# A change to a kernel

A Trainium2 kernel in raw Bass. Each change is traced through the code before it is run; then its result is given, and at the end why.

## The inputs

From the reference program:

~~~python
kernel_name = 'mk_gnn_resnorm_d2_gnn_r8_30dd6c'
~~~

The reference program's inputs, by name, type and shape:

~~~text
x: float32 [6250, 128]
src: int32 [106250]
dst: int32 [106250]
edge_attr_3: float32 [106250, 3]
edge_type_4: int32 [106250]
edge_weight: float32 [106250]
L0_gnn_W_up0: float32 [32, 32]
L0_gnn_W_up1: float32 [32, 32]
L0_gnn_mlp_w0: float32 [8, 64]
L0_gnn_mlp_b0: float32 [64]
L0_gnn_mlp_w1: float32 [64, 64]
L0_gnn_mlp_b1: float32 [64]
L0_gnn_mlp_w2: float32 [64, 128]
L0_gnn_mlp_b2: float32 [128]
L0_gnn_W_out0: float32 [64, 32]
L0_gnn_W_out1: float32 [64, 32]
L1_gnn_W1: float32 [4, 256, 128]
L1_gnn_b1: float32 [4, 128]
L1_gnn_W2: float32 [4, 128, 128]
L1_gnn_b2: float32 [4, 128]
L1_gnn_attn_w: float32 [4, 256]
L1_gnn_attn_b: float32 [4]
L1_gnn_w_ih: float32 [384, 128]
L1_gnn_w_hh: float32 [384, 128]
L1_gnn_b_ih: float32 [384]
L1_gnn_b_hh: float32 [384]
L1_gnn_ln_gamma: float32 [128]
L1_gnn_ln_beta: float32 [128]
~~~

## The kernel

This version passes the check below. Parts that the changes do not touch are left out, as marked.

~~~python
import concourse.bass as bass
from concourse import mybir
from concourse.alu_op_type import AluOpType as ALU
from contextlib import ExitStack
P = 128
N = 6250
E = 106250
H = 128
MUL = 32
NB = 8
T = 4
WIN = 32
TPS = 8
PPS = TPS // 2
SLOTS = 4
STEPS = -(-E // (P * TPS))
TILES = STEPS * TPS
LTILES = TILES + 2 * TPS
NT = -(-N // P)
NP = NT * P
NACC = NP + 16
NACC0 = NP + P
GRP = 7
NG = NT // GRP
PW = H + 1
# ... lines 26 to 28 left out
HALF = P * TPS // 2
# ... lines 30 to 35 left out
def spread(ap, at, n):
    ap = ap.unsqueeze(at)
    shape = list(ap.shape)
    shape[at] = n
    return ap.to_broadcast(shape)
# ... lines 41 to 49 left out
class Mem:
    def __init__(self, nc, ctx):
        self.nc, self.ctx = nc, ctx
    def sb(self, name, shape, dt=f32):
        return self.ctx.enter_context(self.nc.sbuf_tensor(name, shape, dt))
    def ps(self, name, shape, dt=f32):
        return self.ctx.enter_context(self.nc.psum_tensor(name, shape, dt))
# ... lines 57 to 60 left out
def build(nc, a, out):
    top = ExitStack()
    with top:
        m = Mem(nc, top)
        k = dict(
# ... lines 66 to 77 left out
        dram = dict(
            emb=nc.dram_tensor("emb_d", [STEPS + 3, 2 * NB, HALF], f32).ap(),
            node0=nc.dram_tensor("node0_d", [NP, H], f32).ap(),
            p_idx=nc.dram_tensor("p_idx_d", [P, LTILES], u32).ap(),
            q_idx=nc.dram_tensor("q_idx_d", [P, LTILES], u32).ap(),
            key_row=nc.dram_tensor("key_row_d", [STEPS + 2, TPS * P], bf16).ap(),
            x1=nc.dram_tensor("x1_d", [NP, H], f32).ap(),
            x1_t=nc.dram_tensor("x1_t_d", [P, NP], f32).ap(),
            p_tab=nc.dram_tensor("p_tab_d", [NP * T, PW], f32).ap(),
            q_tab=nc.dram_tensor("q_tab_d", [NACC * T, PW], f32).ap(),
        )
        later = update_weights(nc, m)
        with ExitStack() as until_edges1:
# ... lines 91 to 97 stand in the diff
        k["acc_s"] = m.sb("acc_s", [P, NACC])
        edges1(nc, k, dram)
        leftover1(nc, k, dram)
        update(nc, k, dram, later, out)
def layer0_weights(nc, m):
    return dict(
        w0=m.sb("w0", [2 * NB, P]), b0=m.sb("b0", [P, 1]),
        w1=m.sb("w1", [P, P]), b1=m.sb("b1", [P, 1]),
        w2=m.sb("w2", [P, 2 * P]),
        b2=m.sb("b2", [3, 4 * P], bf16), ones=m.sb("ones", [3, P], bf16),
        y=m.sb("y", [P, TILES, 3]),
        dloc=m.sb("dloc0", [P, LTILES]), left=m.sb("left0", [P, LTILES]),
    )
def between_weights(nc, m):
    return dict(
        out_a=m.sb("out_a", [P, MUL]), out_b=m.sb("out_b", [P, MUL]), att=m.sb("att", [P, 2, T]),
        att_b=m.sb("att_b", [P, T]), w_p=m.sb("w_p", [P, T, PW]), w_q=m.sb("w_q", [P, T, PW]),
        bias_q=m.sb("bias_q", [P, T, PW]),
# ... lines 116 to 122 stand in the diff
def load_later(e, a, w, sem):
    pairs = []
    for c in range(3):
        rows = slice(MUL * c, MUL * (c + 1))
        pairs += [(w["out_a"][rows, :], a["W_out1"][MUL:2 * MUL, :]), (w["out_b"][rows, :], a["W_out1"][0:MUL, :])]
    pairs += [(w["out_a"][3 * MUL:P, :], a["W_out0"][0:MUL, :]), (w["out_b"][3 * MUL:P, :], a["W_out0"][MUL:2 * MUL, :])]
    for part, tab in enumerate((w["w_p"], w["w_q"])):
        rows = slice(H * part, H * (part + 1))
# ... lines 131 to 140 stand in the diff
def split3(e, own, src, hi, mid, lo, rest):
    own.then(e.tensor_copy(hi, src))
    own.then(e.tensor_tensor(rest, src, hi, ALU.subtract))
    own.then(e.tensor_copy(mid, rest))
    own.then(e.tensor_tensor(rest, rest, mid, ALU.subtract))
    own.then(e.tensor_copy(lo, rest))
def prepare(nc, a, k, dram, w):
    with ExitStack() as ctx:
        m = Mem(nc, ctx)
# ... lines 150 to 157 left out
        spans = [slice(lo * HALF, hi * HALF) for lo, hi in ((0, SPC // 2), (SPC // 2, SPC))]
# ... lines 159 to 163 left out
        p_idx, q_idx = src_i[:].bitcast(u32), dst_i[:].bitcast(u32)
        n_hit, one = m.sb("n_hit", [P, 2]), m.sb("one", [P, 1])
        norm2 = m.sb("norm2", [P, TILES])
        rows, row = STEPS + 2, TPS * P
        dst_r, type_r = (acc[0:rows, n * row:(n + 1) * row] for n in range(2))
        start_r = acc[0:rows, 2 * row:2 * row + PPS]
        key_r = acc[0:rows, 2 * row + PPS:2 * row + PPS + row // 2].bitcast(bf16)
# ... lines 171 to 175 left out
        x_in = m.sb("x_in", [P, 2, GRP, H])
        x_t = m.sb("x_t", [P, GRP * P])
        tab = m.sb("tab", [P, GRP, H])
        ps_t = m.ps("ps_t", [P, 8, P])
        ps_m = m.ps("ps_m", [P, 8, P])
        ps_n = m.ps("ps_n", [1, 2])
# ... lines 182 to 184 left out
        clear_ok, up_clear, w_clear, gate = (m.sem(n) for n in ("clear_ok", "up_clear", "w_clear", "gate"))
# ... lines 186 to 190 left out
        with nc.Block() as block:
            @block.sync
            def _(e):
                for q in range(ECH):
                    e.dma_start(emb[NB * q:NB * q + NB, :],
                                a["length"][q:q + 1, :].to_broadcast([NB, cols])).then_inc(ld_len, 16)
                e.dma_start(dst_i[:], a["dst"]).then_inc(ld_edge, 16)
                e.dma_start(start_i[:], a["start"].to_broadcast([P, LTILES // 2])).then_inc(ld_edge, 16)
# ... lines 199 to 207 left out
                for half in range(2):
# ... lines 209 to 211 left out
                    e.dma_start(w["w2"][lo:hi, P * half:P * (half + 1)], a["mlp_w2"]).then_inc(ld_w, 16)
                    e.dma_start(w["b0"][lo:hi, :], a["mlp_b0"]).then_inc(ld_w, 16)
                    e.dma_start(w["b1"][lo:hi, :], a["mlp_b1"]).then_inc(ld_w, 16)
                e.dma_start(b2f[:], a["mlp_b2"].to_broadcast([3, P])).then_inc(ld_b2, 16)
# ... lines 216 to 224 left out
                for s in range(3):
                    e.dma_start(dram["emb"][STEPS + s], k["zero"][0:2 * NB, :]).then_inc(stored, 16)
                e.wait_ge(row_ok, 1)
                e.dma_start(dram["key_row"], key_r).then_inc(row_st, 16)
                e.wait_ge(idx_ok, 2)
                e.dma_start(dram["p_idx"], p_idx).then_inc(stored, 16)
                e.dma_start(dram["q_idx"], q_idx).then_inc(stored, 16)
                e.wait_ge(split_ok, 1)
                for r, part in enumerate((b2_hi, b2_mid, b2_lo)):
                    for tile in range(4):
                        e.dma_start(w["b2"][r:r + 1, P * tile:P * (tile + 1)], part[r:r + 1, :])\
# ... lines 236 to 240 left out
            def _(e):
# ... lines 242 to 246 left out
                def node_table(g):
# ... lines 248 to 253 left out
                    e.activation(tab[:], ps_m[:, 0:GRP, :], ACT.Copy, scale=float(MUL) ** -0.5)\
                        .then_inc(tab_ok, 1)
                node_table(0)
                with e.Fori(1, EARLY) as g:
                    node_table(g)
                e.wait_ge(g_own, 3)
                for n, span in enumerate(spans):
                    e.wait_ge(clip_ok, n + 1)
                    e.activation(emb[:, span], emb[:, span], ACT.Square, bias=centre[:], scale=float(NB - 1))\
                        .then_inc(s_own, 1)
                    e.wait_ge(s_own, n + 1)
                    e.activation(emb[:, span], emb[:, span], ACT.Exp, scale=-0.5).then_inc(exp_ok, 1)
                e.wait_ge(norm_ok, 1)
                e.activation(norm2[:], norm2[:], ACT.Sqrt).then_inc(root_ok, 1)
                with e.Fori(EARLY, NG) as g:
                    node_table(g)
            @block.gpsimd
            def _(e):
                own = Own(e, g_own)
                e.memset(w_up[:], 0.0).then_inc(up_clear, 1)
                own.then(e.memset(k["ident"][:], 0.0))
                own.then(e.affine_select(out=k["ident"][:], in_=k["ident"][:], compare_op=ALU.not_equal,
                                         fill=1.0, base=0, pattern=[[-1, P]], channel_multiplier=1))
                own.then(e.iota(centre_i[:], pattern=[[0, 1]], base=0, channel_multiplier=1))
                e.iota(k["part"][:], pattern=[[0, 1]], base=0, channel_multiplier=1,
                       allow_small_or_imprecise_dtypes=True)
                e.iota(k["iota"][:], pattern=[[1, T * P]], base=0, channel_multiplier=0,
                       allow_small_or_imprecise_dtypes=True)
# ... lines 282 to 287 stand in the diff
                def load(g, h):
                    e.dma_start(x_in[:, h], x_g[:, bass.ds(g * GRP, GRP), :]).then_inc(ld_x[h], 16)
                def load_again(g, h):
                    e.wait_ge(tr_ok, g - 1)
                    e.sem_inc(gate, 1)
                    load(g, h)
                def store(g):
                    e.wait_ge(tab_ok, g + 1)
                    e.sem_inc(gate, 1)
                    e.dma_start(node0_g[:, bass.ds(g * GRP, GRP), :], tab[:]).then_inc(tab_st, 16)
                for g in range(2):
                    load(g, g)
                with e.Fori(0, (NG - 3) // 2) as i:
# ... lines 301 to 308 left out
            def _(e):
# ... lines 310 to 312 left out
                own.then(e.tensor_scalar(centre[:], centre_i[:], -1.0, None, ALU.mult))
# ... lines 314 to 318 left out
                own.then(e.tensor_tensor(vec2, vec, vec, ALU.mult))
                e.tensor_reduce(norm2[:], vec2, AX.X, ALU.add).then_inc(norm_ok, 1)
# ... lines 321 to 325 left out
                own.then(e.tensor_tensor(dst_r.rearrange(by_pair, q=PPS), dst_r.bitcast(i32).rearrange(by_pair, q=PPS),
                                         spread(start_r.bitcast(i32), 2, 2 * P), ALU.subtract))
                e.scalar_tensor_tensor(key_r, dst_r, float(T), type_r.bitcast(i32), ALU.mult, ALU.add)\
# ... lines 329 to 331 left out
                pairs = "p (g t) -> p g t"
                own.did(e.scalar_tensor_tensor(p_idx, srcf[:], float(T), k["typef"][:], ALU.mult, ALU.add))
# ... lines 334 to 339 left out
                e.sem_inc(idx_ok, 2)
                for n, span in enumerate(spans):
                    e.wait_ge(exp_ok, n + 1)
                    e.scalar_tensor_tensor(emb[:, span], emb[:, span], float(NB) ** 0.5, mask[:, span],
                                           ALU.mult, ALU.mult).then_inc(emb_ok, 1)
# ... lines 345 to 353 left out
                e.sem_inc(hits_ok, 1)
# ... lines 355 to 361 left out
                e.sem_inc(split_ok, 1)
# ... lines 363 to 387 left out
def start_registers(e, tag):
    return [e.alloc_register(f"{tag}_start{p}") for p in range(PPS)]
def run_starts(e, k, j, regs):
    e.load(regs, k["start"][0:1, bass.ds(j * PPS, PPS)])
    return [e.snap(r, min_val=0, max_val=N) for r in regs]
def gather_loop(e, idx, idx_in, table, buf, landed, used, gate):
    slots = len(landed)
    with e.Fori(0, STEPS // slots) as i:
        for h in range(slots):
            e.wait_ge(idx_in[h], i * 16 + 16)
            e.sem_inc(gate, 1)
            e.wait_ge(used, i * slots + (h + 1))
            e.sem_inc(gate, 1)
            for t in range(TPS):
# ... lines 402 to 404 left out
                ).then_inc(landed[h], 16)
            e.wait_ge(landed[h], i * (16 * TPS) + 16 * TPS)
            e.sem_inc(gate, 1)
# ... lines 408 to 415 left out
        last = e.matmul(ps_w[:, 2 * t:2 * t + 2, :], h2[:, t * P:(t + 1) * P], w["w2"][:], start=False,
                        stop=t % 2 == 1)
# ... lines 418 to 442 left out
def edges0(nc, a, k, dram, w, later):
    with ExitStack() as ctx:
        m = Mem(nc, ctx)
        idx = m.sb("idx0", [P, SLOTS, TPS], u32)
# ... lines 447 to 453 left out
        ps_a = m.ps("ps_a", [P, 2, 4, P])
        idx_in, emb_in, landed = m.sems("idx_in", SLOTS), m.sems("emb_in", 2), m.sems("landed", SLOTS)
        used, gate, h1_mm, h1_ok, h2_mm, h2_ok, w_mm, half_ok, plain_ok, ws_ok, y_ok, own, sum_mm, acc_own = (
            m.sem(n) for n in ("used", "gate0", "h1_mm", "h1_ok", "h2_mm", "h2_ok", "w_mm", "half_ok", "plain_ok",
# ... lines 458 to 460 left out
        with nc.Block() as block:
            @block.sync
            def _(e):
                def load_idx(j, u):
                    e.dma_start(idx[:, u, :], src_v[:, bass.ds(j * TPS, TPS)]).then_inc(idx_in[u], 16)
# ... lines 466 to 474 left out
                with e.Fori(0, STEPS // SLOTS - 1) as i:
                    for u in range(SLOTS):
                        load_emb(i * SLOTS + u, u % 2)
                        e.wait_ge(landed[u], i * (16 * TPS) + 16 * TPS)
# ... lines 479 to 482 left out
                for h in range(2):
                    e.wait_ge(emb_in[h], 16 * (STEPS // 2 + 2 - h))
# ... lines 485 to 488 left out
            def _(e):
                def silu(out, ps, bias, mm, ok, value):
                    e.wait_ge(mm, value)
                    e.activation(out[:], ps[:], ACT.Silu, bias=bias[:]).then_inc(ok, 1)
# ... lines 493 to 509 left out
            def _(e):
# ... lines 511 to 530 left out
                e.sem_inc(acc_own, 2)
                e.sem_inc(plain_ok, 1)
                with e.Fori(0, STEPS // 2) as i:
                    for h in range(2):
                        e.wait_ge(half_ok, i * 2 + (h + 1))
                        e.wait_ge(acc_own, i * 2 + (h + 1))
# ... lines 537 to 543 left out
                        sums(h, 1).then_inc(sum_mm, 1)
            @block.vector
            def _(e):
# ... lines 547 to 551 left out
                def add(j, h):
                    e.load([reg], k["start"][0:1, bass.ds(j * PPS, 1)])
                    at = acc[:, :, bass.ds(e.snap(reg, min_val=0, max_val=N), P)]
                    e.wait_ge(sum_mm, j + 1)
                    e.wait_ge(acc_own, j + 2)
                    e.tensor_tensor(at, at, ps_a[:, h, 0:2, :], ALU.add).then_inc(acc_own, 1)
                def messages(i, u, before):
                    j, h = i * SLOTS + u, u % 2
                    wt, x, mine = tiles_of(ps_w[:, h]), tiles_of(gx[:, u]), msgs[h]
                    s, v, y = x[:, :, 0, :], x[:, :, 1:4, :], w["y"][:, bass.ds(j * TPS, TPS), :]
                    e.wait_ge(landed[u], i * (16 * TPS) + 16 * TPS)
                    e.wait_ge(w_mm, j + 1)
                    mine.ws_product(e, wt, s).then_inc(ws_ok, 1)
                    mine.w0_product(e, wt, s)
                    mine.vy_product(e, v, y).then_inc(own, 1)
                    mine.w2_product(e, wt, v).then_inc(half_ok, 1)
                    e.wait_ge(own, j * 3 + 1)
                    mine.dot_sum(e, 1).then_inc(own, 1)
                    e.wait_ge(half_ok, j + 1)
                    e.sem_inc(used, 1)
# ... lines 572 to 574 left out
                    mine.dot_sum(e, 2).then_inc(own, 1)
                    e.wait_ge(own, j * 3 + 3)
                    mine.w3_product(e, wt).then_inc(plain_ok, 1)
                    one_hot(j + 1, 1 - h)
                e.sem_inc(used, SLOTS)
# ... lines 580 to 586 left out
                e.wait_ge(acc_own, STEPS + 2)
class Turns:
    def __init__(self, turn, gate):
        self.turn, self.gate = turn, gate
    def length(self, plan):
        return sum(x[0] * self.length(x[1]) if isinstance(x[0], int) else 1 for x in plan)
    def emit(self, e, name, plan, done=0, index=()):
        for x in plan:
# ... lines 595 to 600 left out
            else:
                who, work = x
                if who == name:
                    e.wait_ge(self.turn, done + 1)
                    e.sem_inc(self.gate, 1)
                    work(e, index).then_inc(self.turn, 1)
                done = done + 1
def run_if_left(nc, k, m, layer, plan):
    turns = Turns(m.sem("turn"), m.sem("turn_gate"))
    with nc.Block() as block:
        def part(name):
            def run(e):
                flag = e.alloc_register(f"left{layer}_{name}")
                e.load([flag], k["n_left"][0:1, layer:layer + 1])
                with e.If_ne(flag, 0):
                    if name == "sync":
                        e.sem_inc(turns.turn, 1)
# ... lines 618 to 622 left out
def arrived(e, sem, value, turn_nop):
    e.wait_ge(sem, value)
    e.sem_inc(turn_nop, 1)
    return e.nop()
def gather_all(e, idx, table, buf, sem):
    for t in range(TPS):
        e.indirect_dma_start(out=buf[:, t, :], out_offset=None, in_=table,
                             in_offset=bass.IndirectOffsetOnAxis(ap=idx[:, t:t + 1], axis=0)).then_inc(sem, 16)
def leftover0(nc, a, k, dram, w):
    with ExitStack() as ctx:
        m = Mem(nc, ctx)
        idx, emb = m.sb("idx_l", [P, TPS], u32), m.sb("emb_l", [2 * NB, HALF])
# ... lines 635 to 637 left out
        ps_h, ps_w, ps_a = m.ps("ps_hl", [P, HALF]), m.ps("ps_wl", [P, TPS, H]), m.ps("ps_al", [P, 2, P])
# ... lines 639 to 642 left out
        def load(e, index):
            j, = index
            e.dma_start(emb[:], dram["emb"][bass.ds(j, 1)].rearrange("s r n -> (s r) n")).then_inc(in_l, 16)
            e.dma_start(idx[:], src_v[:, bass.ds(j * TPS, TPS)]).then_inc(in_l, 16)
# ... lines 647 to 669 left out
        def add(e, index):
# ... lines 671 to 685 left out
def leftover1(nc, k, dram):
    with ExitStack() as ctx:
        m = Mem(nc, ctx)
        idx, idx_q = m.sb("idx_r", [P, TPS], u32), m.sb("idx_rq", [P, TPS], u32)
        gp, gq = m.sb("gp_r", [P, TPS, PW]), m.sb("gq_r", [P, TPS, PW])
        hid, score = m.sb("hid_r", [P, TPS, H]), m.sb("score_r", [P, TPS])
        sc_t = m.sb("sc_tr", [P, TPS, T])
        hot, hot_n = m.sb("hot_r", [P, TPS, T * P]), m.sb("hot_nr", [P, TPS, P])
        at_key, at_node = m.sb("at_key", [P, TPS]), m.sb("at_node_r", [P, TPS])
        ps_g, ps_s = m.ps("ps_gr", [P, T * P]), m.ps("ps_sr", [T, P])
        in_r, gather_r, nop = m.sem("in_r"), m.sem("gather_r"), m.sem("nop_r")
        def load(e, index):
            j, = index
            cols = bass.ds(j * TPS, TPS)
            e.dma_start(idx[:], dram["p_idx"][:, cols]).then_inc(in_r, 16)
# ... lines 701 to 726 left out
        def add(e, index):
            at = k["acc"][:, bass.ds(index[1] * (T * P), T * P)]
            at_s = k["acc_s"][0:T, bass.ds(index[1] * P, P)]
# ... lines 730 to 740 left out
def between(nc, a, k, dram, later):
    with ExitStack() as ctx:
# ... lines 743 to 754 left out
        w_clear, w_ok, x_ld, x_used, o_mm, sum_ok, var_ok, root_ok, x1_ok, gate = (
# ... lines 756 to 766 left out
        with nc.Block() as block:
            @block.sync
            def _(e):
                pad = (NACC - NP) * T
                e.dma_start(dram["q_tab"][NP * T:NACC * T, :], k["zero"][0:pad, 0:PW]).then_inc(z_st, 16)
                for s in (*p_st, *q_st, x1_st, xt_st):
                    e.sem_inc(s, 16)
                def store_x1(g):
                    e.wait_ge(x1_ok, g + 1)
                    e.dma_start(x1_g[:, bass.ds(g * GRP, GRP), :], x1[:]).then_inc(x1_st, 16)
                def store_x1_t(g):
                    e.wait_ge(t1_ok, g + 1)
                    e.dma_start(dram["x1_t"][:, bass.ds(g * (GRP * P), GRP * P)], x1_t[:]).then_inc(xt_st, 16)
# ... lines 780 to 798 left out
            def _(e):
                e.memset(w_out[:], 0.0).then_inc(w_clear, 1)
                acc = k["acc"][:, 0:2 * NACC0].rearrange("p (b n) -> p b n", b=2)
                e.sem_inc(o_mm, 1)
                e.sem_inc(x_used, 1)
                def load(g):
                    e.wait_ge(x_used, g + 1)
                    e.sem_inc(gate, 1)
                    e.dma_start(x_in[:], x_g[:, bass.ds(g * GRP, GRP), :]).then_inc(x_ld, 16)
                def copy(g):
                    e.wait_ge(o_mm, g + 1)
                    e.tensor_copy(sums[:], acc[:, :, bass.ds(g * (GRP * P), GRP * P)]).then_inc(sums_ok, 1)
# ... lines 811 to 846 left out
            def _(e):
# ... lines 848 to 870 left out
                for s in (p_ok, q_ok):
                    e.sem_inc(s, 1)
# ... lines 873 to 884 left out
            def _(e):
                e.wait_ge(w_clear, 1)
                for c in range(3):
                    rows, vec = slice(MUL * c, MUL * (c + 1)), slice(MUL + c, MUL + c + 3 * (MUL - 1) + 1, 3)
# ... lines 889 to 894 left out
                e.tensor_copy(w_q[:, :, H], att[:, 1, :]).then_inc(w_ok, 1)
# ... lines 896 to 899 left out
                def residual(g):
# ... lines 901 to 903 left out
                    e.scalar_tensor_tensor(x1[:], ps_o[:, 0:GRP, :], 1.0 / ((2 * MUL) ** 0.5 * 16.0), x_in[:],
                                           ALU.mult, ALU.add).then_inc(sum_ok, 1)
                def statistics(g, tiles):
                    if tiles.start == 0:
                        e.wait_ge(sum_ok, g * 4 + 1)
                        e.sem_inc(x_used, 1)
# ... lines 910 to 913 left out
                def variance(g):
                    e.wait_ge(sum_ok, g * 4 + 2)
                    e.sem_inc(gate_v, 1)
# ... lines 917 to 920 left out
                    e.tensor_scalar(rstd[:], mv[:, :, 1], LN_EPS, None, ALU.add).then_inc(var_ok, 1)
# ... lines 922 to 933 left out
                def clear(g):
                    e.wait_ge(sums_ok, g + 1)
                    e.tensor_copy(acc[:, :, bass.ds(g * (GRP * P), GRP * P)], zeros)
                def receiver(g, t):
                    e.wait_ge(q_mm, g * GRP + (t + 1))
                    for n, piece in enumerate(pieces):
                        if t == piece.start:
                            e.wait_ge(q_st[n], g * 16 + 16)
                    e.tensor_tensor(q_buf[:, t, :].rearrange("p (b n) -> p b n", b=2), ps_q[:, :, 0:2 * PW],
                                    bias, ALU.add).then_inc(q_ok, 1)
# ... lines 944 to 946 left out
                with e.Fori(0, NG - 1) as g:
# ... lines 948 to 952 left out
def norm_stats(e, x, stats, mv, rstd, own, at, var_ok, gate):
    for t in range(GRP):
        last = e.bn_stats(stats[:, t, :], x[:, t, :])
    last.then_inc(own, 1)
    e.wait_ge(own, at + 1)
    e.sem_inc(gate, 1)
    for t in range(GRP):
        last = e.bn_aggr(mv[:, t, :], stats[:, t, :])
    last.then_inc(own, 1)
    e.wait_ge(own, at + 2)
    e.tensor_scalar(rstd[:], mv[:, :, 1], LN_EPS, None, ALU.add).then_inc(var_ok, 1)
def norm_apply(e, x, out, mv, rstd, tiles=slice(0, GRP)):
    for t in range(tiles.start, tiles.stop):
        last = e.tensor_scalar(out[:, t, :], x[:, t, :], mv[:, t, 0:1], rstd[:, t:t + 1],
                               ALU.subtract, ALU.mult)
    return last
def edges1(nc, k, dram):
    with ExitStack() as ctx:
        m = Mem(nc, ctx)
        QT = TPS // 2
        idx = m.sb("idx1", [P, SLOTS, TPS], u32)
        gp = m.sb("gp", [P, SLOTS, TPS, PW])
        win = m.sb("win", [P, 2, PPS, PW])
        key_row = m.sb("key_row", [P, 2, TPS * P], bf16)
        hot = m.sb("hot1", [P, 2, TPS, P])
        hot_n = m.sb("hot_n", [P, 2, TPS, WIN])
# ... lines 979 to 1028 stand in the diff
            @block.gpsimd
            def _(e):
# ... lines 1031 to 1048 stand in the diff
                    for t in range(QT * q, QT * (q + 1)):
                        last = e.matmul(ps_e[:, t, 0:PW], hot_x[:, h, t, :], win[:, h, t // 2, :],
                                        start=True, stop=True)
                    last.then_inc(e_mm, 1)
                e.wait_ge(hx_ok, 1)
                e.wait_ge(win_in[0], 16 * PPS)
                for q in range(2):
                    receivers(0, q)
                with e.Fori(0, STEPS // 2) as i:
                    for h in range(2):
                        e.wait_ge(hx_ok, i * 2 + (h + 2))
                        e.wait_ge(win_in[1 - h], i * (16 * PPS) + 16 * PPS * (1 + h))
                        for q in range(2):
                            e.wait_ge(pre_ok, i * 4 + (2 * h + q + 1))
                            receivers(1 - h, q)
                        e.wait_ge(hot_ok, i * 2 + (h + 1))
                        for q in range(2):
                            e.wait_ge(hid_ok, i * 4 + (2 * h + q + 1))
                            for t in range(QT * q, QT * (q + 1)):
# ... lines 1068 to 1076 stand in the diff
                def rows_hot(h, value):
                    e.wait_ge(row_in[h], value)
                    e.tensor_scalar(hot_x[:, h].rearrange("p t n -> p (t n)"), key_row[:, h, :], k["part"][:], None,
                                    ALU.is_equal).then_inc(hx_ok, 1)
                def one_hot(tiles, h):
                    e.tensor_tensor(hot_n[:, h], spread(k["iota"][:, 0:WIN], 1, TPS),
                                    spread(k["dloc"][:, tiles], 2, WIN), ALU.is_equal)
                    e.tensor_tensor(hot_t[:, h], spread(k["iota"][:, 0:T], 1, TPS),
                                    spread(k["typef"][:, tiles], 2, T), ALU.is_equal)
                    e.tensor_tensor(hot[:, h], spread(k["iota"][:, 0:P], 1, TPS),
                                    spread(k["key"][:, tiles], 2, P), ALU.is_equal).then_inc(hot_ok, 1)
                regs = start_registers(e, "sum1")
                def adds(j, h):
                    starts = run_starts(e, k, j, regs)
# ... lines 1091 to 1101 stand in the diff
                    for q in range(2):
                        mine = slice(QT * q, QT * (q + 1))
                        e.wait_ge(e_mm, j * 2 + (q + 1))
                        e.tensor_tensor(hid[:, h, mine, :], ps_e[:, mine, 0:PW], gp[:, u, mine, :],
                                        ALU.add).then_inc(pre_ok, 1)
                    rows_hot(h, i * (16 * SLOTS // 2) + 16 * (u // 2 + 2))
                    e.wait_ge(pre_ok, j * 2 + 2)
                    e.sem_inc(used, 1)
                    if before:
# ... lines 1111 to 1125 stand in the diff
                    for u in range(SLOTS):
                        edge_rows(i, u, True)
                adds(STEPS - 1, 1)
                for s in (acc_own, score_own):
                    e.wait_ge(s, STEPS * PPS + 1)
def update(nc, k, dram, later, out):
    with ExitStack() as ctx:
        m = Mem(nc, ctx)
        half_n = GRP * P // 2
        w2, b2, w_ih, w_hh, b_ih, b_hh, gamma, beta = (later[n] for n in (
            "w2", "b2", "w_ih", "w_hh", "b_ih", "b_hh", "gamma", "beta"))
        b_rz = m.sb("b_rz", [P, 2])
        x1_t, agg_t = m.sb("x1_tu", [P, 2, half_n]), m.sb("agg_t", [P, 2, half_n])
        r, z, cand, diff, both, new_t = (m.sb(n + "_u", [P, 2, half_n]) for n in (
            "r", "z", "cand", "diff", "both", "new_t"))
        x1, x1_beta, new, mid, y = (m.sb(n + "_u", [P, GRP, H]) for n in ("x1", "x1_beta", "new", "mid", "y"))
        stats, mv, rstd = m.sb("stats_u", [P, GRP, 6]), m.sb("mv_u", [P, GRP, 2]), m.sb("rstd_u", [P, GRP])
        ps_a, ps_n = m.ps("ps_au", [P, 2, 512]), m.ps("ps_nu", [P, 8, P])
        ps_r, ps_z, ps_i, ps_h = (m.ps(f"ps_{n}u", [P, 512])[:, 0:half_n] for n in "rzih")
# ... lines 1145 to 1155 left out
        with nc.Block() as block:
            @block.sync
            def _(e):
                e.sem_inc(xt_used, 2)
                e.sem_inc(x_used, 1)
                with e.Fori(0, NG) as g:
                    rows = bass.ds(g * GRP, GRP)
                    e.wait_ge(xt_used, g * 2 + 2)
                    e.dma_start(x1_t[:], dram["x1_t"][:, bass.ds(g * (GRP * P), GRP * P)]
                                .rearrange("p (b n) -> p b n", b=2)).then_inc(xt_ld, 16)
                    e.wait_ge(x_used, g + 1)
                    e.dma_start(x1[:], x1_g[:, rows, :]).then_inc(x_ld, 16)
            @block.gpsimd
            def _(e):
                def both_sum(g, b):
                    e.wait_ge(tanh_ok, g * 2 + (b + 1))
                    e.tensor_tensor(both[:, b, :], x1_t[:, b, :], cand[:, b, :], ALU.add).then_inc(both_ok, 1)
                def beta_sum(g):
                    e.wait_ge(x_ld, g * 16 + 16)
                    e.wait_ge(res_ok, g + 1)
                    e.tensor_tensor(x1_beta[:], x1[:], spread(beta[:], 1, GRP), ALU.add).then_inc(beta_ok, 1)
                    e.wait_ge(beta_ok, g + 1)
                    e.sem_inc(x_used, 1)
# ... lines 1179 to 1181 left out
                def group(g, norm):
# ... lines 1183 to 1188 left out
                    e.sem_inc(xt_used, 1)
# ... lines 1190 to 1193 left out
                def store(g):
                    e.wait_ge(out_ok, g + 2)
                    e.sem_inc(gate_p, 1)
                    e.dma_start(out_g[:, bass.ds(g * GRP, GRP), :], y[:]).then_inc(out_st, 16)
# ... lines 1198 to 1200 left out
                with e.Fori(1, NG) as g:
# ... lines 1202 to 1207 left out
            def _(e):
                def gates(g, b):
                    for out_s, ps, bias, n in ((r, ps_r, b_rz[:, 0:1], 1), (z, ps_z, b_rz[:, 1:2], 2)):
                        e.wait_ge(gate_mm, g * 8 + (b * 4 + n))
                        e.activation(out_s[:, b, :], ps, ACT.Sigmoid, bias=bias).then_inc(rz_ok, 1)
                    e.wait_ge(cand_ok, g * 2 + (b + 2))
                    e.activation(cand[:, b, :], cand[:, b, :], ACT.Tanh, bias=b_ih[:, 2:3]).then_inc(tanh_ok, 1)
                def sums(g, b):
                    e.wait_ge(a_mm, g * 2 + (b + 1))
                    e.activation(agg_t[:, b, :], ps_a[:, b, 0:half_n], ACT.Copy).then_inc(a_ok, 1)
                def nodes(g):
# ... lines 1219 to 1224 left out
                e.preload_act_table(ACT.Sigmoid)
# ... lines 1226 to 1228 left out
                with e.Fori(0, NG - 1) as g:
                    group(g)
                    sums(g + 1, 0)
                    sums(g + 1, 1)
                    nodes(g)
                group(NG - 1)
                nodes(NG - 1)
            @block.tensor
            def _(e):
                acc = k["acc"][:].rearrange("p (n t) -> p t n", t=T)
                def sums(g):
                    for b in range(2):
# ... lines 1241 to 1247 stand in the diff
                    for b in range(2):
                        e.wait_ge(a_ok, g * 2 + (b + 1))
                        for ps, free, value, parts in (
                                (ps_r, rz_ok, g * 4 + (2 * b + 1), ((agg_t, w_ih, 0), (x1_t, w_hh, 0))),
                                (ps_z, rz_ok, g * 4 + (2 * b + 2), ((agg_t, w_ih, 1), (x1_t, w_hh, 1))),
                                (ps_h, mul_ok, g * 2 + (b + 1), ((x1_t, w_hh, 2),)),
                                (ps_i, cand_ok, g * 2 + (b + 1), ((agg_t, w_ih, 2),))):
                            e.wait_ge(free, value)
                            for s, (x, wt, c) in enumerate(parts):
                                last = e.matmul(ps, wt[:, c * H:(c + 1) * H], x[:, b, :], start=s == 0,
# ... lines 1258 to 1267 left out
                e.sem_inc(rz_ok, 2)
                for s in (mul_ok, cand_ok, out_ok, res_ok, new_used):
                    e.sem_inc(s, 1)
# ... lines 1271 to 1274 left out
                with e.Fori(1, NG - 1) as g:
# ... lines 1276 to 1281 left out
            def _(e):
                NORM = 6
                def candidate(g, b):
                    e.wait_ge(rz_ok, g * 4 + (2 * b + 3))
                    e.wait_ge(gate_mm, g * 8 + (4 * b + 3))
                    e.scalar_tensor_tensor(cand[:, b, :], ps_h, b_hh[:, 2:3], r[:, b, :], ALU.add, ALU.mult)\
# ... lines 1288 to 1290 left out
                    e.tensor_tensor(cand[:, b, :], cand[:, b, :], ps_i, ALU.add).then_inc(cand_ok, 1)
                def blend(g, b):
# ... lines 1293 to 1295 left out
                    if b:
                        e.sem_inc(xt_used, 1)
                    e.wait_ge(rz_ok, g * 4 + (2 * b + 4))
                    e.tensor_tensor(diff[:, b, :], diff[:, b, :], z[:, b, :], ALU.mult).then_inc(own_f, 1)
                    e.wait_ge(own_f, g * 4 + (2 * b + 2))
                    e.wait_ge(both_ok, g * 2 + (b + 1))
                    e.tensor_tensor(new_t[:, b, :], both[:, b, :], diff[:, b, :], ALU.add).then_inc(new_t_ok, 1)
# ... lines 1303 to 1305 left out
                def norms(g):
# ... lines 1307 to 1309 left out
                    e.sem_inc(new_used, 1)
                    e.tensor_tensor(mid[:], mid[:], spread(gamma[:], 1, GRP), ALU.mult).then_inc(own_n, 1)
                    e.wait_ge(own_n, g * NORM + 4)
                    e.wait_ge(beta_ok, g + 1)
                    e.tensor_tensor(mid[:], mid[:], x1_beta[:], ALU.add).then_inc(res_ok, 1)
# ... lines 1315 to 1329 left out
                e.tensor_tensor(b_rz[:], b_ih[:, 0:2], b_hh[:, 0:2], ALU.add).then_inc(b_ok, 1)
# ... lines 1331 to 1385 left out
~~~

## The check

Each version is built for the chip and then run in the instruction-level simulator with its race detector on. The run must end, and the outputs must be finite and agree with the reference within bounds. A version can fail by a data race, a semaphore race, a deadlock, NaN or inf, wrong values, a read of memory that it has not written, or a refusal by the build. The simulator fills memory that was never written with NaN and refuses most reads of bytes that still belong to an earlier tile.

## Change 1, to the kernel above

~~~diff
--- before.py
+++ after.py
@@ -91,7 +91,7 @@
             later.update(between_weights(nc, Mem(nc, until_edges1)))
             with ExitStack() as layer0:
                 w = layer0_weights(nc, Mem(nc, layer0))
-                prepare(nc, a, k, dram, w)
+                prepare(nc, a, k, dram, dict(w, b2_1=later["b2"]))
                 edges0(nc, a, k, dram, w, later)
                 leftover0(nc, a, k, dram, w)
             between(nc, a, k, dram, later)
@@ -116,7 +116,7 @@
     )
 def update_weights(nc, m):
     return dict(
-        w2=m.sb("w2_1", [P, T, H]), b2=m.sb("b2_1", [T, H]), w_ih=m.sb("w_ih", [P, 3 * H]),
+        w2=m.sb("w2_1", [P, T, H]), b2=m.sb("b2_1", [P, H]), w_ih=m.sb("w_ih", [P, 3 * H]),
         w_hh=m.sb("w_hh", [P, 3 * H]), b_ih=m.sb("b_ih", [P, 3]), b_hh=m.sb("b_hh", [P, 3]),
         gamma=m.sb("gamma", [P, H]), beta=m.sb("beta", [P, H]),
     )
@@ -131,10 +131,11 @@
         pairs += [(w["att"][:, part, :], a["attn_wT"][rows, :]),
                   (tab[:, :, 0:H], a["W1"][:, rows, :].rearrange("t i o -> i t o"))]
     pairs += [(w["bias_q"][:, :, 0:H], spread(a["b1"], 0, P)), (w["att_b"][:], a["attn_b"].to_broadcast([P, T])),
-              (w["w2"][:], a["W2"].rearrange("t i o -> i t o")), (w["b2"][:], a["b2"]),
+              (w["w2"][:], a["W2"].rearrange("t i o -> i t o")),
               (w["w_ih"][:], a["w_ihT"]), (w["w_hh"][:], a["w_hhT"]), (w["b_ih"][:], a["b_ihT"]),
               (w["b_hh"][:], a["b_hhT"]), (w["gamma"][:], a["gamma"].to_broadcast([P, H])),
               (w["beta"][:], a["beta"].to_broadcast([P, H]))]
+    pairs += [(w["b2"][WIN * p:WIN * p + T, :], a["b2"]) for p in range(PPS)]
     for to, source in pairs:
         e.dma_start(to, source).then_inc(sem, 16)
     return len(pairs)
@@ -282,6 +283,7 @@
                 e.memset(w["w0"][:], 0.0).then_inc(w_clear, 1)
                 e.memset(w["w1"][:], 0.0).then_inc(w_clear, 1)
                 e.memset(w["w2"][:], 0.0).then_inc(w_clear, 1)
+                e.memset(w["b2_1"][:], 0.0)
                 e.memset(k["zero"][:], 0.0).then_inc(clear_ok, 1)
                 x_g = a["x"].rearrange("(t p) f -> p t f", p=P)
                 node0_g = dram["node0"].rearrange("(t p) f -> p t f", p=P)
@@ -979,50 +981,35 @@
         hot_t = m.sb("hot_t", [P, 2, TPS, T])
         hot_x = m.sb("hot_x", [P, 2, TPS, P])
         hid = m.sb("hid", [P, 2, TPS, PW])
-        score, sc = m.sb("score", [P, 2, TPS]), m.sb("sc", [P, TPS, T])
+        score, sc = m.sb("score", [P, 2, TPS]), m.sb("sc", [P, 2, PPS, WIN])
         ps_e = m.ps("ps_e", [P, TPS, 2 * P])
         ps_g = m.ps("ps_g", [P, 2, PPS, P])
-        ps_s = m.ps("ps_s", [T, 2, PPS, P])
+        ps_s = m.ps("ps_s", [P, 2, PPS, WIN])
         idx_in, landed = m.sems("idx_in1", SLOTS), m.sems("landed1", SLOTS)
         win_in, row_in = m.sems("win_in", 2), m.sems("row_in", 2)
-        (used, gate, hot_ok, hx_ok, e_mm, pre_ok, score_ok, hid_ok, sc_ok, sum_mm, acc_own, score_own) = (
+        (used, gate, hot_ok, hx_ok, e_mm, pre_ok, score_ok, hid_ok, sc_ok, sum_mm, acc_own, score_own, zero_ok) = (
             m.sem(n + "_1") for n in ("used", "gate", "hot_ok", "hx_ok", "e_mm", "pre_ok", "score_ok", "hid_ok",
-                                      "sc_ok", "sum_mm", "acc_own", "score_own"))
+                                      "sc_ok", "sum_mm", "acc_own", "score_own", "zero_ok"))
         with nc.Block() as block:
+            def load_windows(e, regs, j, h):
+                for p, start in enumerate(run_starts(e, k, j, regs)):
+                    e.dma_start(win[:, h, p, :], dram["q_tab"][bass.ds(start * T, P), :]).then_inc(win_in[h], 16)
+            def load_row(e, j, h):
+                e.dma_start(key_row[:, h, :], dram["key_row"][bass.ds(j, 1), :].to_broadcast([P, TPS * P]))\
+                    .then_inc(row_in[h], 16)
+            def load_idx(e, j, u):
+                e.dma_start(idx[:, u, :], dram["p_idx"][:, bass.ds(j * TPS, TPS)]).then_inc(idx_in[u], 16)
             @block.sync
             def _(e):
                 regs = start_registers(e, "window")
-                def load_windows(j, h):
-                    for p, start in enumerate(run_starts(e, k, j, regs)):
-                        e.dma_start(win[:, h, p, :], dram["q_tab"][bass.ds(start * T, P), :]).then_inc(win_in[h], 16)
-                def load_row(j, h):
-                    e.dma_start(key_row[:, h, :], dram["key_row"][bass.ds(j, 1), :].to_broadcast([P, TPS * P]))\
-                        .then_inc(row_in[h], 16)
-                def load_idx(j, u):
-                    e.dma_start(idx[:, u, :], dram["p_idx"][:, bass.ds(j * TPS, TPS)]).then_inc(idx_in[u], 16)
                 for u in range(SLOTS):
-                    load_idx(u, u)
+                    load_idx(e, u, u)
                 for h in range(2):
-                    load_row(h, h)
-                    load_windows(h, h)
+                    load_row(e, h, h)
+                    load_windows(e, regs, h, h)
                 for h in range(2):
                     e.wait_ge(hx_ok, h + 1)
-                    load_row(h + 2, h)
-                with e.Fori(0, STEPS // SLOTS - 1) as i:
-                    for u in range(SLOTS):
-                        h = u % 2
-                        e.wait_ge(e_mm, i * (2 * SLOTS) + (2 * u + 2))
-                        load_windows(i * SLOTS + (u + 2), h)
-                        e.wait_ge(hx_ok, i * SLOTS + (u + 3))
-                        load_row(i * SLOTS + (u + 4), h)
-                        e.wait_ge(landed[u], i * (16 * TPS) + 16 * TPS)
-                        load_idx(i * SLOTS + (u + SLOTS), u)
-                for j in range(STEPS - SLOTS, STEPS):
-                    e.wait_ge(e_mm, 2 * j + 2)
-                    load_windows(j + 2, j % 2)
-                    if j + 4 < STEPS + 2:
-                        e.wait_ge(hx_ok, j + 3)
-                        load_row(j + 4, j % 2)
+                    load_row(e, h + 2, h)
                 for h in range(2):
                     e.wait_ge(win_in[h], 16 * PPS * (STEPS // 2 + 1))
                     e.wait_ge(row_in[h], 16 * (STEPS // 2 + 1))
@@ -1031,18 +1018,35 @@
                 gather_loop(e, idx, idx_in, dram["p_tab"], gp, landed, used, gate)
             @block.scalar
             def _(e):
+                regs = start_registers(e, "window_a")
+                def rows(j, h):
+                    for q in range(2):
+                        e.wait_ge(pre_ok, j * 2 + (q + 1))
+                        mine = slice(QT * q, QT * (q + 1))
+                        e.activation(score[:, h, mine], hid[:, h, mine, H], ACT.Sigmoid).then_inc(score_ok, 1)
+                        e.wait_ge(score_ok, j * 2 + (q + 1))
+                        for t in range(QT * q, QT * (q + 1)):
+                            last = e.activation(hid[:, h, t, 0:H], hid[:, h, t, 0:H], ACT.Relu,
+                                                scale=score[:, h, t:t + 1])
+                        last.then_inc(hid_ok, 1)
                 e.preload_act_table(ACT.Sigmoid)
-                with e.Fori(0, STEPS // 2) as i:
-                    for h in range(2):
-                        for q in range(2):
-                            e.wait_ge(pre_ok, i * 4 + (2 * h + q + 1))
-                            mine = slice(QT * q, QT * (q + 1))
-                            e.activation(score[:, h, mine], hid[:, h, mine, H], ACT.Sigmoid).then_inc(score_ok, 1)
-                            e.wait_ge(score_ok, i * 4 + (2 * h + q + 1))
-                            for t in range(QT * q, QT * (q + 1)):
-                                last = e.activation(hid[:, h, t, 0:H], hid[:, h, t, 0:H], ACT.Relu,
-                                                    scale=score[:, h, t:t + 1])
-                            last.then_inc(hid_ok, 1)
+                with e.Fori(0, STEPS // SLOTS - 1) as i:
+                    for u in range(SLOTS):
+                        h = u % 2
+                        rows(i * SLOTS + u, h)
+                        e.wait_ge(e_mm, i * (2 * SLOTS) + (2 * u + 2))
+                        load_windows(e, regs, i * SLOTS + (u + 2), h)
+                        e.wait_ge(hx_ok, i * SLOTS + (u + 3))
+                        load_row(e, i * SLOTS + (u + 4), h)
+                        e.wait_ge(landed[u], i * (16 * TPS) + 16 * TPS)
+                        load_idx(e, i * SLOTS + (u + SLOTS), u)
+                for j in range(STEPS - SLOTS, STEPS):
+                    rows(j, j % 2)
+                    e.wait_ge(e_mm, 2 * j + 2)
+                    load_windows(e, regs, j + 2, j % 2)
+                    if j + 4 < STEPS + 2:
+                        e.wait_ge(hx_ok, j + 3)
+                        load_row(e, j + 4, j % 2)
             @block.tensor
             def _(e):
                 def receivers(h, q):
@@ -1068,9 +1072,9 @@
                                 e.matmul(ps_g[:, h, t // 2, :], hid[:, h, t, 0:H], hot[:, h, t, :],
                                          start=t % 2 == 0, stop=t % 2 == 1)
                         e.wait_ge(sc_ok, i * 2 + (h + 1))
-                        for t in range(TPS):
-                            last = e.matmul(ps_s[:, h, t // 2, 0:WIN], sc[:, t, :], hot_n[:, h, t, :],
-                                            start=t % 2 == 0, stop=t % 2 == 1)
+                        for n in range(2):
+                            last = e.matmul(ps_s[:, h], sc[:, n].rearrange("p g w -> p (g w)"), hot_n[:, h, n::2, :],
+                                            start=n == 0, stop=n == 1)
                         last.then_inc(sum_mm, 1)
             @block.vector
             def _(e):
@@ -1091,11 +1095,12 @@
                     e.wait_ge(sum_mm, j + 1)
                     for p in range(PPS):
                         at = k["acc"][:, bass.ds(starts[p] * T, P)]
-                        at_s = k["acc_s"][0:T, bass.ds(starts[p], WIN)]
+                        mine = slice(WIN * p, WIN * p + T)
+                        at_s = k["acc_s"][mine, bass.ds(starts[p], WIN)]
                         e.wait_ge(acc_own, j * PPS + (p + 1))
                         e.tensor_tensor(at, at, ps_g[:, h, p, :], ALU.add).then_inc(acc_own, 1)
                         e.wait_ge(score_own, j * PPS + (p + 1))
-                        e.tensor_tensor(at_s, at_s, ps_s[:, h, p, 0:WIN], ALU.add).then_inc(score_own, 1)
+                        e.tensor_tensor(at_s, at_s, ps_s[mine, h, p, :], ALU.add).then_inc(score_own, 1)
                 def edge_rows(i, u, before):
                     j, h = i * SLOTS + u, u % 2
                     e.wait_ge(landed[u], i * (16 * TPS) + 16 * TPS)
@@ -1111,15 +1116,20 @@
                         adds(j - 1, 1 - h)
                     e.wait_ge(score_ok, j * 2 + 2)
                     e.wait_ge(hot_ok, j + 1)
-                    e.tensor_tensor(sc[:], hot_t[:, h], spread(score[:, h, :], 2, T), ALU.mult).then_inc(sc_ok, 1)
+                    for n in range(2):
+                        last = e.tensor_tensor(sc[:, n, :, 0:T], hot_t[:, h, n::2, :],
+                                               spread(score[:, h, n::2], 2, T), ALU.mult)
+                    last.then_inc(sc_ok, 1)
                     one_hot(bass.ds(j * TPS + TPS, TPS), 1 - h)
-                e.memset(k["acc_s"][0:T, :], 0.0)
                 e.sem_inc(used, SLOTS)
-                for s in (acc_own, score_own):
-                    e.sem_inc(s, 1)
                 for h in range(2):
                     rows_hot(h, 16)
                 one_hot(slice(0, TPS), 0)
+                e.memset(sc[:], 0.0).then_inc(zero_ok, 1)
+                e.memset(k["acc_s"][:], 0.0).then_inc(zero_ok, 1)
+                e.wait_ge(zero_ok, 2)
+                for s in (acc_own, score_own):
+                    e.sem_inc(s, 1)
                 for u in range(SLOTS):
                     edge_rows(0, u, u > 0)
                 with e.Fori(1, STEPS // SLOTS) as i:
@@ -1241,7 +1251,7 @@
                         nodes = bass.ds(g * (GRP * P) + b * half_n, half_n)
                         for t in range(T):
                             e.matmul(ps_a[:, b, 0:half_n], w2[:, t, :], acc[:, t, nodes], start=t == 0, stop=False)
-                        e.matmul(ps_a[:, b, 0:half_n], b2[:], k["acc_s"][0:T, nodes], start=False, stop=True)\
+                        e.matmul(ps_a[:, b, 0:half_n], b2[:], k["acc_s"][:, nodes], start=False, stop=True)\
                             .then_inc(a_mm, 1)
                 def gates(g):
                     e.wait_ge(xt_ld, g * 16 + 16)
~~~

### Trace

1. Hunks in order.
- build: `prepare` gets `dict(w, b2_1=later["b2"])`.
- update_weights: `b2_1` goes from [T, H] to [P, H].
- load_later: one b2 load becomes PPS = 4 loads, at partitions 0, 32, 64 and 96.
- prepare, gpsimd: `e.memset(w["b2_1"][:], 0.0)`, with no increment.
- edges1 buffers: `sc` becomes [P, 2, 4, 32], `ps_s` becomes [P, 2, 4, 32], and semaphore `zero_ok` is new.
- edges1 loads: the steady window, key-row and index loads move from sync to scalar.
- edges1 tensor: eight score matmuls become two, with M = 128 and N = 128.
- edges1 vector: `at_s` and `ps_s` are sliced at `WIN * p`; `sc` is built in two instructions; the memset of `acc_s` moves, one of `sc` is new, and they are followed by a wait.
- update: the b2 matmul contracts over 128 partitions.

2. Weight rows. `dict(w, b2_1=...)` adds a key and leaves layer 0's own `b2` alone. `later` is allocated from the top stack, so the tile outlives prepare. `prepare` receives no other part of `later`, while `edges0` does, so the four loads belong to a later block than the memset. Can a load land before the zeros? The memset carries no semaphore of its own; the block boundary separates them. `k["part"]` crosses the same boundary: its iota has no increment either and `rows_hot` reads it in edges1. The printed lines show no access to `b2_1` inside prepare's block other than the memset. The call of load_later is left out; `return len(pairs)` counts the three extra DMAs. The rows are 32p..32p+3 and a["b2"] is [T, H], so the shapes match.

3. Does [P, H] cost space? H fp32 values per partition is 512 B, as before. `sc` grows from 128 B to 1024 B. The growth is 896 B and the left-out allocations prevent a total, so no sum is formed.

4. Score matmul by index. lhsT is `sc[:, n]` flattened to column 32g + w, and rhs is `hot_n[:, h, n::2, :]`, [128, 4, 32]. Output row 32g + w, column (p, c), is the sum over edges of sc[n, g, w] × hot_n[2p + n, c]. The block g = p is the wanted one: `hot_t[:, h, n::2, :]` puts tile 2g + n in group g, and n = 0, 1 covers both tiles of a pair. `n::2` on 8 tiles gives 0, 2, 4, 6 or 1, 3, 5, 7, four each. `spread(score[:, h, n::2], 2, T)` is [P, 4, 4], matching `sc[:, n, :, 0:T]`. The add reads `ps_s[mine, h, p, :]`, exactly row block p and column block p. Cross blocks with g ≠ p are written but never read.

5. PSUM. `ps_e` takes 8 × 256 × 4 = 8192 B, four banks; `ps_g` takes 4096 B, two banks; `ps_s` now takes 1024 B. Both halves h therefore share one bank, where each half formerly filled 2 KiB. First question: does `start=n == 0` harm the other half? The Trainium skill's PSUM page says the start clears bits over the bank and written quadrants, and keeps the data. The other half's group is finished by then, and the n = 1 matmul of the same half follows directly, so its bits are set and it adds.

6. Second question: can TensorE write the shared bank while VectorE reads the other half, which that page calls a collision? TensorE writes for step j after `e.wait_ge(sc_ok, i * 2 + (h + 1))`, that is sc_ok ≥ j + 1. VectorE produces that increment after `adds(j - 1, 1 - h)` in program order; the ScalarE/VectorE queues are strict FIFO, so the reads precede the increment. The other way, `adds(j)` waits `sum_mm` ≥ j + 1, put on the last matmul, and matmuls complete in order.
- j = 0: no adds, sc_ok 1, write half 0, sum_mm 1.
- j = 1: adds(0) waits sum_mm 1, reads half 0, then sc_ok 2 releases half 1.
- j = 103: adds(102), sc_ok 104, sum_mm 104, then `adds(STEPS - 1, 1)`.
Reads and writes strictly alternate; the shared bank is safe.

7. `sc` is single. Its rewrite for j + 1 follows `adds(j)`, which waited sum_mm j + 1, so the matmuls that read it are done. The first of the two writes has no increment of its own, but the second completes behind it in VectorE's FIFO. Its zero columns 4..31 come from `e.memset(sc[:], 0.0)`, and `e.wait_ge(zero_ok, 2)` stands before any `edge_rows`.

8. `acc_s`. The memset now covers 128 partitions, and the wait stands before the sem_incs of `acc_own` and `score_own`. Neither semaphore is needed by the two `rows_hot` or the first `one_hot`, so the later place blocks nothing. `at_s`, out and the PSUM input all start at partition 32p, with only one PSUM input. The window reaches at most 6250 + 32 = 6282, below NACC = 6288. leftover1 still uses rows 0..3, which are block p = 0.

9. Update. lhsT is b2 [128, 128], and rhs is acc_s [128, 448]. Rows 32p + t contribute b2[t] × block p, whose sum over p is the former product. Other rows are zero on both sides, written by the two memsets. No NaN enters.

10. Moved loads, ordering. `win_in[0]` receives 64 from sync. Scalar's first `load_windows` to half 0 waits e_mm ≥ 2, which TensorE reaches only after waiting win_in[0] ≥ 64; the two sources do not mix. Scalar's row 4 waits hx_ok ≥ 3, and that third rows_hot waited row_in[0] ≥ 32, so sync's row 2 has landed. Index 4 waits landed[0] ≥ 128, which requires the gather to have passed idx_in[0] ≥ 16. Middle trip j = 50 (i = 12, u = 2): e_mm ≥ 102, hx_ok ≥ 53, landed[2] ≥ 1664: the same bounds as the removed code.

11. Moved loads, progress. Could scalar now block what feeds its own waits? At j = 0, rows(0) needs pre_ok 2, which needs only sync's windows and rows and the gather. Then e_mm 2 is already met; hx_ok 3 comes from edge_rows 0 once sync's row 2 lands, before that step's score wait. At j, TensorE needs windows j + 1, issued by scalar in trip j − 1 after rows(j − 1); these need nothing of step j's scores. VectorE at step j waits score_ok 2j + 2; rows(j) follows trip j − 1, whose last waits are hx_ok j + 2 and landed of j − 1, both already passed in edge_rows j − 1. No cycle.

12. Last trips. The Fori covers j = 0..99. The tail 100..103 loads windows 102..105 and rows 104, 105. Each half gets 53 sets, matching `16 * PPS * (STEPS // 2 + 1)` and the row wait left on sync. Start indices reach 105 × 4 + 3 = 423, below LTILES // 2 = 424.

13. Legality. Plain DMAs may be issued from ACT. `e.load` on scalar uses its own four registers under a new tag. Register pressure on scalar cannot be counted from the print, and the Trainium skill does not say.

14. Weighing. No fault was followed to a failure. The riskiest new access is VectorE's read of `ps_s[mine, h, p, :]` in a bank now shared with TensorE's next half; `e.wait_ge(sc_ok, i * 2 + (h + 1))` behind `adds(j - 1, 1 - h)` closes it. The unincremented b2 memset comes second, resting on the block boundary. The forecast is a pass.

Verdict before the run: it passes the check (chance of passing: 86 in 100).

### Result

The version passed the check. It also gave the right result on a Trainium2 chip.

## Why change 1 passed

A near version read memory that it had not written, or went out of bounds:

~~~text
RuntimeError: Attempt to read data for sbuf tensor b2_1 (id: 18) accessed memory that's partially uninitialized
~~~

From that version to this one:

~~~diff
--- before.py
+++ after.py
@@ -92,5 +92,5 @@
             with ExitStack() as layer0:
                 w = layer0_weights(nc, Mem(nc, layer0))
-                prepare(nc, a, k, dram, w)
+                prepare(nc, a, k, dram, dict(w, b2_1=later["b2"]))
                 edges0(nc, a, k, dram, w, later)
                 leftover0(nc, a, k, dram, w)
@@ -284,4 +284,5 @@
                 e.memset(w["w1"][:], 0.0).then_inc(w_clear, 1)
                 e.memset(w["w2"][:], 0.0).then_inc(w_clear, 1)
+                e.memset(w["b2_1"][:], 0.0)
                 e.memset(k["zero"][:], 0.0).then_inc(clear_ok, 1)
                 x_g = a["x"].rearrange("(t p) f -> p t f", p=P)
~~~

The update matmul is where this could most easily have broken. `e.matmul(ps_a[:, b, 0:half_n], b2[:], k["acc_s"][:, nodes], start=False, stop=True)` now contracts over all 128 partitions of `b2_1`, where it formerly used T = 4.

The four DMAs `(w["b2"][WIN * p:WIN * p + T, :], a["b2"])` write partitions 0-3, 32-35, 64-67 and 96-99, which is 16 rows. The other 112 rows get a value only from `e.memset(w["b2_1"][:], 0.0)` in `prepare`. The new argument `dict(w, b2_1=later["b2"])` gives that line the tile.

The near version lacks exactly those two lines, and its message names `b2_1` as "partially uninitialized". The reader is likely this matmul; the message does not name the instruction. The zeros in `acc_s` would not excuse the gap, because the message refuses the read itself. The rule that every contracted row needs a writer follows from the code and the message.

With both operands filled, rows 32p + t add b2[t] times block p, which is the former sum.

The score bank now shared by both halves also holds: `sc_ok` for step j follows `adds(j - 1, 1 - h)` in VectorE order, and `adds` waits `sum_mm`, so reads and writes alternate.

The trace in hindsight. Steps 2 and 9 decided it: step 2 separates the unincremented memset from the loads by the block boundary, and step 9 finds every row of both matmul operands written. Step 6 closes the shared PSUM bank.



Step 2 places the four loads in a later block by inference, since the call of `load_later` is left out; the pass bears this out. Step 13 left scalar's register count open; the build accepted it. Step 14 ranked the shared bank above the `b2_1` fill; the near run shows that the lack of the fill alone suffices to fail.

To carry over. When a matmul's contraction is widened from a few partitions to all 128, list which rows of both operands the loads write, and find the line that fills every other row before the first read.
